# A change to a kernel

A Trainium2 kernel in raw Bass for eight cores. Each change is traced through the code before it is run; then its result is given, and at the end why.

## The inputs

From the reference program:

~~~python
kernel_name = 'mk_prb_d1_jaxref_1024_09bb2d'
def setup_inputs(seed: int = 0):
    np.random.seed(seed)
    _w = jnp.asarray
    def _L0_attn_setup():
        import jax, jax.numpy as jnp
        from jax import lax
        import numpy as np
        import math
        EMBED_DIM = 1024
        NUM_HEADS = 16
        REDUCTION = 2
        key = jax.random.key(seed)
        ks = jax.random.split(key, 11)
        B, N, C = (2, 4096, EMBED_DIM)
        s = 1.0 / math.sqrt(C)
        return {'x': jax.random.normal(ks[0], (B, N, C), jnp.float32), 'q_w': jax.random.normal(ks[1], (C, C), jnp.float32) * s, 'q_b': jax.random.normal(ks[2], (C,), jnp.float32) * s, 'k_w': jax.random.normal(ks[3], (C, C), jnp.float32) * s, 'k_b': jax.random.normal(ks[4], (C,), jnp.float32) * s, 'v_w': jax.random.normal(ks[5], (C, C), jnp.float32) * s, 'v_b': jax.random.normal(ks[6], (C,), jnp.float32) * s, 'conv_w': jax.random.normal(ks[7], (C, 1, 3), jnp.float32) * 0.5, 'conv_b': jax.random.normal(ks[8], (C,), jnp.float32) * 0.1, 'out_w': jax.random.normal(ks[9], (C, C), jnp.float32) * s, 'out_b': jax.random.normal(ks[10], (C,), jnp.float32) * s}
    _L0_attn_in = _L0_attn_setup()
    def _L0_ffn_setup():
        import jax, jax.numpy as jnp
        import numpy as np
        H = 1024
        I = 4096
        E = 4
        LN_EPS = 1e-12
        def _layer_norm(x, gamma, beta, eps=LN_EPS):
            mu = jnp.mean(x, axis=-1, keepdims=True)
            var = jnp.mean(jnp.square(x - mu), axis=-1, keepdims=True)
            return (x - mu) * jax.lax.rsqrt(var + eps) * gamma + beta
        key = jax.random.key(seed)
        ks = jax.random.split(key, 8)
        B, S = (4, 512)
        scale = 0.02
        return {'hidden_states': jax.random.normal(ks[0], (B, S, H), jnp.float32), 'W_router': jax.random.normal(ks[1], (H, E), jnp.float32) * scale, 'W1': jax.random.normal(ks[2], (E, H, I), jnp.float32) * scale, 'b1': jax.random.normal(ks[3], (E, I), jnp.float32) * scale, 'Wo': jax.random.normal(ks[4], (I, H), jnp.float32) * scale, 'bo': jax.random.normal(ks[5], (H,), jnp.float32) * scale, 'ln_gamma': jnp.ones((H,), jnp.float32), 'ln_beta': jnp.zeros((H,), jnp.float32)}
    _L0_ffn_in = _L0_ffn_setup()
    _d = {
        "L0_attn_x": _L0_attn_in["x"],
        "L0_attn_q_w": _L0_attn_in["q_w"],
        "L0_attn_q_b": _L0_attn_in["q_b"],
        "L0_attn_k_w": _L0_attn_in["k_w"],
        "L0_attn_k_b": _L0_attn_in["k_b"],
        "L0_attn_v_w": _L0_attn_in["v_w"],
        "L0_attn_v_b": _L0_attn_in["v_b"],
        "L0_attn_conv_w": _L0_attn_in["conv_w"],
        "L0_attn_conv_b": _L0_attn_in["conv_b"],
        "L0_attn_out_w": _L0_attn_in["out_w"],
        "L0_attn_out_b": _L0_attn_in["out_b"],
        "L0_ffn_W_router": _L0_ffn_in["W_router"],
        "L0_ffn_W1": _L0_ffn_in["W1"],
        "L0_ffn_b1": _L0_ffn_in["b1"],
        "L0_ffn_Wo": _L0_ffn_in["Wo"],
        "L0_ffn_bo": _L0_ffn_in["bo"],
        "L0_ffn_ln_gamma": _L0_ffn_in["ln_gamma"],
        "L0_ffn_ln_beta": _L0_ffn_in["ln_beta"],
    }
    _x0 = _d["L0_attn_x"]
    _d["L0_attn_x"] = jax.random.normal(jax.random.fold_in(jax.random.key(seed), 1), (16, 2048, 1024), dtype=_x0.dtype)
    del _x0
    return _d
~~~

## The kernel

This version passes the check below. Parts that the changes do not touch are left out, as marked.

~~~python
import numpy as np
import contextlib
import concourse.bass as bass
import concourse.mybir as mybir
from concourse.bass_utils import run_bass_kernel_spmd
F32 = mybir.dt.float32
BF16 = mybir.dt.bfloat16
I32 = mybir.dt.int32
U8 = mybir.dt.uint8
AF = mybir.ActivationFunctionType
ALU = mybir.AluOpType
AX = mybir.AxisListType
N_CORES = 8
D = 1024
CC = 8
NE = 4
NIS = 8
NH = 16
# ... lines 19 to 27 left out
class Emitter:
    def __init__(self):
        self.ops = {e: [] for e in ENGS}
    def emit(self, eng, fn, waits=(), incs=()):
        ws = tuple((s, v) for (s, v) in waits if v and v > 0)
        for s, k in incs:
            s.n += k
        self.ops[eng].append((fn, ws, tuple(incs)))
    def run(self, eng_name, eng):
        for fn, waits, incs in self.ops[eng_name]:
# ... lines 38 to 42 left out
def pack_inputs(inputs):
# ... lines 44 to 57 left out
    d["wr"] = f(wr.reshape(CC, 128, NE).transpose(1, 0, 2).reshape(128, CC * NE))
    w1 = np.asarray(inputs["L0_ffn_W1"], np.float32)
    d["w1"] = f(w1.reshape(NE, CC, 128, NIS, 512).transpose(0, 3, 2, 1, 4)
                .reshape(NE * NIS, 128, CC * 512))
    b1 = np.asarray(inputs["L0_ffn_b1"], np.float32)
    d["b1"] = f(b1.reshape(NE, 32, 128).transpose(0, 2, 1).reshape(NE * 128, 32))
    wo = np.asarray(inputs["L0_ffn_Wo"], np.float32)
    d["wo"] = f(wo.reshape(NIS, 4, 128, D).transpose(0, 2, 1, 3).reshape(NIS, 128, 4 * D))
# ... lines 66 to 75 left out
def build_nc(seq=2048, nb=2, debug=False):
    NT = seq // 128
    KEYS = seq // 2
    NKC = KEYS // 128
    NKB = max(1, KEYS // 512)
    NQB = seq // 512
    NTB = NQB
    XCOL = seq + 8
    nc = bass.Bass("TRN2", target_bir_lowering=False)
    x_d = nc.dram_tensor("x", [nb * seq, D], F32, kind="ExternalInput").ap()
    out_d = nc.dram_tensor("out", [nb * seq, D], F32, kind="ExternalOutput").ap()
    qwT_d = nc.dram_tensor("qwT", [128, CC * D], F32, kind="ExternalInput").ap()
    kwT_d = nc.dram_tensor("kwT", [128, CC * D], F32, kind="ExternalInput").ap()
    vwT_d = nc.dram_tensor("vwT", [128, CC * D], F32, kind="ExternalInput").ap()
    owT_d = nc.dram_tensor("owT", [128, CC * D], F32, kind="ExternalInput").ap()
    qb_d = nc.dram_tensor("qb", [128, CC], F32, kind="ExternalInput").ap()
    kb_d = nc.dram_tensor("kb", [128, CC], F32, kind="ExternalInput").ap()
    convw_d = nc.dram_tensor("convw", [128, CC * 3], F32, kind="ExternalInput").ap()
    convb_d = nc.dram_tensor("convb", [128, CC], F32, kind="ExternalInput").ap()
    wr_d = nc.dram_tensor("wr", [128, CC * NE], F32, kind="ExternalInput").ap()
    w1_d = nc.dram_tensor("w1", [NE * NIS, 128, CC * 512], F32, kind="ExternalInput").ap()
# ... lines 97 to 103 stand in the diff
    perm_d = nc.dram_tensor("perm_d", [n_slots, 1], I32, kind="Internal").ap()
    tri_d = nc.dram_tensor("tri", [128, 128], F32, kind="ExternalInput").ap()
    eye_d = nc.dram_tensor("eye", [128, 128], F32, kind="ExternalInput").ap()
    st = contextlib.ExitStack()
    def sb(name, shape, dt):
        return st.enter_context(nc.sbuf_tensor(name, shape, dt))
# ... lines 110 to 120 stand in the diff
    sWo = [mksem(f"sWo{i}") for i in range(NIS)]
    sB1 = [mksem(f"sB1_{i}") for i in range(2)]
    sXG = [mksem(f"sXG{i}") for i in range(2)]
    sXA = [mksem(f"sXA{i}") for i in range(2)]
    sYO = [mksem(f"sYO{i}") for i in range(2)]
    sRT, sRT2, sRT3 = mksem("sRT"), mksem("sRT2"), mksem("sRT3")
    sT = mksem("sT")
    sSC = mksem("sSC")
    sV = mksem("sV")
    sG = mksem("sG")
    E = Emitter()
# ... lines 132 to 137 left out
    perm = sb("perm", [128, n_slots // 128], I32)
    convw_sb = sb("convw_sb", [128, CC * 3], F32)
    convb_sb = sb("convb_sb", [128, CC], F32)
    wr_f = sb("wr_f", [128, CC * NE], F32)
    vb_bf = sb("vb_bf", [1, D], BF16)
    eye_bf = sb("eye_bf", [128, 128], BF16)
    onesq_bf = sb("onesq_bf", [128, 128], BF16)
    murstd = sb("murstd", [128, 2 * nb * NT], F32)
    masks_all = sb("masks_all", [128, nb * NT * NE], F32)
# ... lines 147 to 149 left out
    arena_ctx = contextlib.ExitStack()
    xnT = arena_ctx.enter_context(nc.sbuf_tensor("xnT", [128, CC, XCOL], BF16))
    arena = arena_ctx.enter_context(nc.sbuf_tensor("arena", [128, 6 * D], F32))
# ... lines 153 to 157 left out
    mark = {
# ... lines 159 to 167 left out
    def barrier(extra=()):
        t, sc, v = sT.n, sSC.n, sV.n
        for eng in ENGS:
            w = []
            if eng != "tensor":
                w.append((sT, t))
            if eng != "scalar":
                w.append((sSC, sc))
            if eng != "vector":
                w.append((sV, v))
            w += list(extra)
            E.emit(eng, None, waits=w)
    def startup():
        sctx = contextlib.ExitStack()
        for dst, src in [(eye_f, eye_d), (qb_sb, qb_d), (kb_sb, kb_d),
                         (convw_sb, convw_d), (convb_sb, convb_d), (wr_f, wr_d)]:
            E.emit("gpsimd", lambda g, d_=dst, s_=src: g.dma_start(d_[:, :], s_[:, :]),
                   incs=[(sCONST, 16)])
        E.emit("gpsimd", lambda g: g.dma_start(vb_bf[:, :], rows_d[4:5, :]), incs=[(sCONST, 16)])
        E.emit("gpsimd", lambda g: g.dma_start(eye_bf[:, :], eye_d[:, :]), incs=[(sCONST, 16)])
        ld_consts = sCONST.n
        mark["consts"] = ld_consts
        E.emit("vector", lambda v: v.memset(onesq_bf[:, :], 1.0))
        E.emit("vector", lambda v: v.memset(ones_f[:, :], 1.0))
        E.emit("vector", lambda v: v.memset(ones_bf[:, :], 1.0))
        E.emit("vector", lambda v: v.memset(xnT[:, :, 0:8], 0.0))
        E.emit("vector", lambda v: v.memset(cst[:, 0:1], LN1_EPS))
        E.emit("vector", lambda v: v.memset(cst[:, 1:2], LN2_EPS), incs=[(sV, 1)])
        mark["ones_v"] = sV.n
# ... lines 197 to 229 stand in the diff
        ptr0 = ctxA.enter_context(nc.psum_tensor(f"psA_tr0_{b}", [128, 128], F32))
        ptr1 = ctxA.enter_context(nc.psum_tensor(f"psA_tr1_{b}", [128, 128], F32))
        ps_r = ctxA.enter_context(nc.psum_tensor(f"psA_r_{b}", [128, 2 * NE], F32))
        xnT32 = ctxA.enter_context(nc.sbuf_tensor(f"xnT32_{b}", [128, CC, 128], F32))
        dump_t = ctxA.enter_context(nc.sbuf_tensor(f"dumpA_{b}", [128, D], F32))
        ptr = [ptr0, ptr1]
        m_masks_prev = 0
        m_masks_par = [0, 0]
        m_evac = [0] * (2 * CC)
        NTOT = nb * NT
        xsl = [arena[:, 0:2 * D], arena[:, 4 * D:6 * D]]
        xn = arena[:, 2 * D:4 * D]
# ... lines 242 to 255 left out
        def emit_load(k):
            par = k % 2
            g0 = b * NT + 2 * k
            E.emit("sync", lambda s, g_=g0, p_=par: s.dma_start(
                xsl[p_].rearrange("p (a d) -> p a d", a=2),
                x_d[g_ * 128:(g_ + 2) * 128, :].rearrange("(a p) d -> p a d", p=128)),
                waits=[(sV, m_xslot_free[par]), (sV, mark["arena_fin"]),
# ... lines 263 to 265 left out
        def emit_accums(k):
            par = k % 2
            so = 8 * par
            xb = xsl[par]
            for a in range(2):
                w0 = ([(sX[par], loads[k]), (sV, m_stats_free[par]),
                       (sV, mark["arena_fin"] if k < 2 else 0),
                       (sT, mark["xnT_free"] if k < 2 else 0)]
# ... lines 274 to 278 left out
                E.emit("scalar", lambda s, xb_=xb, a_=a, so_=so: s.activation(
                    dump_t[:, :], xb_[:, a_ * D:(a_ + 1) * D], AF.Square,
                    accum_out=stats[:, so_ + 2 + a_:so_ + 3 + a_]),
                    waits=[(sSC, sSC.n)], incs=[(sSC, 1)])
            ms0s[k] = sSC.n
        def emit_smalls_lnexp(k):
            par = k % 2
            so = 8 * par
            g0 = b * NT + 2 * k
            E.emit("vector", lambda v, so_=so, g_=g0: v.tensor_scalar(
                murstd[:, g_:g_ + 2], stats[:, so_:so_ + 2], 1.0 / D, None, op0=ALU.mult),
# ... lines 290 to 296 left out
            E.emit("vector", lambda v, so_=so, g_=g0: v.tensor_tensor(
                stats[:, so_ + 6:so_ + 8], murstd[:, g_:g_ + 2], murstd[:, g_:g_ + 2],
# ... lines 299 to 310 left out
            E.emit("scalar", lambda s, so_=so, g_=g0: s.activation(
                murstd[:, NTOT + g_:NTOT + g_ + 2], stats[:, so_ + 6:so_ + 8],
# ... lines 313 to 315 left out
        def emit_xn(k):
            par = k % 2
            g0 = b * NT + 2 * k
            xb = xsl[par]
            for a in range(2):
                E.emit("vector", lambda v, xb_=xb, a_=a, g_=g0 + a: v.tensor_scalar(
                    xn[:, a_ * D:(a_ + 1) * D], xb_[:, a_ * D:(a_ + 1) * D],
                    murstd[:, g_:g_ + 1], murstd[:, NTOT + g_:NTOT + g_ + 1],
                    op0=ALU.subtract, op1=ALU.mult),
# ... lines 325 to 336 stand in the diff
            t0 = 2 * k
            m_router_prev2 = 0
            last_tr = 0
            for a in range(2):
                t = t0 + a
                for cc in range(CC):
                    ci = a * CC + cc
                    tp = ci % 2
                    E.emit("tensor", lambda t_, cc_=cc, tp_=tp, a_=a: t_.transpose(
                        ptr[tp_][:, :], xn[:, a_ * D + cc_ * 128:a_ * D + (cc_ + 1) * 128],
                        eye_f[:, :]),
                        waits=[(sV, mxns[k]), (sV, m_evacV[ci - 2]),
                               (sT, mark["xnT_free"] if (k == 0 and ci == 0) else 0)],
# ... lines 350 to 352 left out
                    E.emit("vector", lambda v, cc_=cc, tp_=tp: v.tensor_copy(
                        xnT32[:, cc_, :], ptr[tp_][:, :]),
# ... lines 355 to 358 left out
                    E.emit("scalar", lambda s, cc_=cc, t_=t: s.copy(
                        xnT[:, cc_, 8 + t_ * 128:8 + (t_ + 1) * 128], xnT32[:, cc_, :]),
                        waits=[(sV, m_evacV[ci]),
                               (sT, mark["xnT_free"] if (k == 0 and ci == 0) else 0)],
                        incs=[(sSC, 1)])
                    m_evacS[ci] = sSC.n
                for cc in range(CC):
                    ci = a * CC + cc
                    w = [(sV, m_evacV[ci])]
                    if cc == 0:
                        w.append((sV, m_lgt_prev[0]))
                    E.emit("tensor", lambda t_, cc_=cc, a_=a, f_=(cc == 0), l_=(cc == CC - 1):
                           t_.matmul(ps_r[:, 4 * a_:4 * a_ + 4], xnT32[:, cc_, :],
                                     wr_f[:, cc_ * NE:(cc_ + 1) * NE], start=f_, stop=l_),
                           waits=w, incs=[(sT, 1)] if cc == CC - 1 else ())
# ... lines 374 to 381 left out
        def emit_masks(k):
# ... lines 383 to 385 left out
            g0 = b * NT + 2 * k
            mo = NE * g0
            mprev = 0
            for e in range(NE):
                js = [j for j in range(NE) if j != e]
                ops = [ALU.is_gt if j < e else ALU.is_ge for j in js]
                w0 = [(sV, mlgts[k]), (sV, mprev), (sSC, ms2s[k])]
                if k == 0 and e == 0:
                    w0.append((sT, mark["masksT_free"]))
                E.emit("vector", lambda v, e_=e, mo_=mo, j_=js[0], o_=ops[0]: v.tensor_tensor(
                    masks_all[:, mo_ + e_:mo_ + e_ + 5:4], lgt[:, e_:e_ + 5:4],
                    lgt[:, j_:j_ + 5:4], op=o_),
                    waits=w0)
                E.emit("vector", lambda v, e_=e, so_=so, j_=js[1], o_=ops[1]: v.tensor_tensor(
                    stats[:, so_ + 4:so_ + 6], lgt[:, e_:e_ + 5:4],
                    lgt[:, j_:j_ + 5:4], op=o_))
                E.emit("vector", lambda v, e_=e, so_=so, j_=js[2], o_=ops[2]: v.tensor_tensor(
                    stats[:, so_ + 6:so_ + 8], lgt[:, e_:e_ + 5:4],
                    lgt[:, j_:j_ + 5:4], op=o_),
# ... lines 405 to 418 left out
        for kpair in range(NP):
            if kpair == 0:
                emit_load(0)
                emit_accums(0)
            emit_smalls_lnexp(kpair)
            if kpair + 1 < NP:
                emit_load(kpair + 1)
                emit_accums(kpair + 1)
            emit_xn(kpair)
# ... lines 428 to 441 stand in the diff
        v_sb = ctx.enter_context(nc.sbuf_tensor(f"v{b}", [128, NKC, NH, 65], BF16))
        wslot = ctx.enter_context(nc.sbuf_tensor(f"wslot{b}", [128, CC * D], BF16))
# ... lines 444 to 450 stand in the diff
            return sQW.n
        m_conv = 0
        for cc in range(CC):
            t1 = xnT[:, cc, 7:7 + 2 * (KEYS - 1) + 1:2]
            t2 = xnT[:, cc, 8:8 + 2 * (KEYS - 1) + 1:2]
            t3 = xnT[:, cc, 9:9 + 2 * (KEYS - 1) + 1:2]
            E.emit("vector", lambda v, t_=t1, cc_=cc: v.tensor_scalar(
                ar_fa[:, 0:KEYS], t_, convw_sb[:, 3 * cc_:3 * cc_ + 1], None, op0=ALU.mult),
                waits=[(sSC, m_A), (sV, mark["arena_fin"]), (sV, m_conv)],
                incs=[(sV, 1)])
            mvc = sV.n
            E.emit("vector", lambda v, t_=t2, cc_=cc: v.scalar_tensor_tensor(
                ar_fb[:, 0:KEYS], t_, convw_sb[:, 3 * cc_ + 1:3 * cc_ + 2], ar_fa[:, 0:KEYS],
                op0=ALU.mult, op1=ALU.add),
                waits=[(sV, mvc)], incs=[(sV, 1)])
            mvc = sV.n
            E.emit("vector", lambda v, t_=t3, cc_=cc: v.scalar_tensor_tensor(
                ar_fa[:, 0:KEYS], t_, convw_sb[:, 3 * cc_ + 2:3 * cc_ + 3], ar_fb[:, 0:KEYS],
                op0=ALU.mult, op1=ALU.add),
                waits=[(sV, mvc)], incs=[(sV, 1)])
            mvc = sV.n
            E.emit("vector", lambda v, cc_=cc: v.tensor_scalar(
                xdT[:, cc_, :], ar_fa[:, 0:KEYS], convb_sb[:, cc_:cc_ + 1], None, op0=ALU.add),
# ... lines 474 to 476 left out
        with (nc.psum_tensor(f"psC0{b}", [128, 512], F32) as pc0,
              nc.psum_tensor(f"psC1{b}", [128, 512], F32) as pc1):
# ... lines 479 to 482 left out
            for oc in range(CC):
                for tb in range(NQB):
                    pp = kmm % 2
                    kmm += 1
                    for cc in range(CC):
                        w = [(sQW, mq), (sSC, m_A), (sSC, m_ev[pp])] if cc == 0 else []
                        E.emit("tensor", lambda t_, oc_=oc, tb_=tb, cc_=cc, pp_=pp: t_.matmul(
# ... lines 490 to 493 left out
                            waits=w, incs=[(sT, 1)] if cc == CC - 1 else ())
# ... lines 495 to 502 left out
            for oc in range(CC):
                for kb in range(NKB):
# ... lines 505 to 507 left out
                    for cc in range(CC):
                        w = [(sQW, mk_), (sV, m_conv_all), (sSC, m_ev[pp])] if cc == 0 else []
                        E.emit("tensor", lambda t_, oc_=oc, kb_=kb, cc_=cc, pp_=pp, kl=klen:
# ... lines 511 to 514 left out
                               waits=w, incs=[(sT, 1)] if cc == CC - 1 else ())
# ... lines 516 to 523 left out
            E.emit("vector", lambda v: v.memset(v_sb[:, :, :, 64:65], 1.0),
                   waits=[(sV, mark["attn_free"])], incs=[(sV, 1)])
# ... lines 526 to 561 left out
        with (nc.psum_tensor(f"psS0{b}", [128, 1024], F32) as ps_s0,
              nc.psum_tensor(f"psS1{b}", [128, 1024], F32) as ps_s1,
              nc.psum_tensor(f"psOT0{b}", [128, 512], F32) as ps_ot0,
              nc.psum_tensor(f"psOT1{b}", [128, 512], F32) as ps_ot1,
              nc.psum_tensor(f"psOT2{b}", [128, 512], F32) as ps_ot2,
              nc.psum_tensor(f"psBC{b}", [128, 512], F32) as ps_bc):
# ... lines 568 to 602 left out
            def sigma_recip(pend):
                (pqb, ph_), pr = pend
                sl = (pqb * NH + ph_) % 2
                E.emit("vector", lambda v, r_=pr, sl_=sl: v.reciprocal(
                    rrows[sl_], ring[r_][64:65, :]),
                    waits=[(sT, m_ot[(pqb, ph_)]), (sT, m_bcpar[sl])], incs=[(sV, 1)])
                m_recip[(pqb, ph_)] = sV.n
            def sigma_rest(pend):
                nonlocal m_rcbc, m_otp_free
                (pqb, ph_), pr = pend
                sl = (pqb * NH + ph_) % 2
# ... lines 614 to 631 left out
            def load_xt(gt):
                px = gt % 2
                E.emit("sync", lambda s, gt_=gt, px_=px: s.dma_start(
                    ar_xbuf[px_], x_d[b * seq + gt_ * 128:b * seq + (gt_ + 1) * 128, :]),
                    waits=[(sV, m_xt_done.get(gt - 2, 0))], incs=[(sX[px], 16)])
# ... lines 637 to 679 left out
            for qb in range(NQB):
                for h in range(NH):
                    hp_, hh = h // 2, h % 2
                    eoff = (h % 2) * NKC * 512
                    for pair in range(NKC // 2):
# ... lines 685 to 689 left out
                        for j in range(2):
                            w = []
                            if j == 0:
                                if gp >= 2:
                                    w.append((sSC, pair_exp[gp - 2]))
                                else:
                                    w.append((sSC, m_kqv_sc))
                                    w.append((sV, m_v_done))
                            E.emit("tensor", lambda t_, hp2=hp_, hh2=hh, p_=pair, qb_=qb, par_=spar, j_=j:
                                   t_.matmul(ps_s[par_][:, j_ * 512:(j_ + 1) * 512],
                                             kT[64 * hh2:64 * (hh2 + 1), hp2,
                                                (2 * p_ + j_) * 128:(2 * p_ + j_ + 1) * 128],
# ... lines 702 to 710 left out
                            waits=we, incs=[(sSC, 1)])
                        m_exp[((qb, h), pair)] = sSC.n
                        pair_exp[gp] = sSC.n
                    if pend is not None:
                        sigma_recip(pend)
                    if pend2 is not None:
                        sigma_rest(pend2)
                        if pend2[0][1] == NH - 1:
# ... lines 719 to 732 stand in the diff
    TILE = 256
    NJ = (NTOK + NE * (TILE - 1)) // TILE
    NSL = NJ * (TILE // 128)
    NW1SLOT = 6
    def route():
        barrier()
        ctx = contextlib.ExitStack()
        def rsb(name, shape, dt=F32):
            return ctx.enter_context(nc.sbuf_tensor("rt_" + name, shape, dt))
        NTT = nb * NT
        NM = NTT * NE
# ... lines 744 to 748 left out
        cnt = rsb("cnt", [128, 4 * NE])
        cnti = rsb("cnti", [128, NE], I32)
# ... lines 751 to 754 left out
        zero = rsb("zero", [128, D])
        jio = rsb("jio", [1, NJ], I32)
        jf = rsb("jf", [1, 3 * NJ])
        pp = ctx.enter_context(nc.psum_tensor("rt_ps", [128, NM], F32))
        pt = ctx.enter_context(nc.psum_tensor("rt_pt", [128, NM], F32))
        def dve(fn, waits=()):
            E.emit("vector", fn, waits=list(waits) + [(sV, sV.n)], incs=[(sV, 1)])
# ... lines 762 to 767 left out
        E.emit("gpsimd", lambda g: g.iota(jio[:, :], [[1, NJ]], base=0, channel_multiplier=0),
               incs=[(sG, 1)])
        m_jio = (sG, sG.n)
        dve(lambda v: v.memset(onesf[:, :], 1.0))
        dve(lambda v: v.memset(fill[:, :], NTOK))
        m_fill = dve(lambda v: v.memset(zero[:, :], 0.0))
        E.emit("sync", lambda s: s.dma_start(perm_d.rearrange("(p t) o -> p (t o)", p=128), fill[:, :]),
               waits=[m_fill], incs=[(sRT2, 16)])
        E.emit("sync", lambda s: s.dma_start(xn_d[NTOK:NTOK + 128, :], zero[:, :]),
# ... lines 777 to 782 stand in the diff
        E.emit("tensor", lambda t: t.matmul(pt[:, :], onesf[:, :], masks_all[:, :], start=True, stop=True),
               waits=[m_fill], incs=[(sT, 1)])
        m_pt = (sT, sT.n)
        dve(lambda v: v.tensor_copy(pre[:, :], pp[:, :]), [m_pt])
        dve(lambda v: v.tensor_copy(tot[:, :], pt[:, :]))
        dve(lambda v: v.tensor_copy(cum[0][:, :], tot[:, :]))
        cur, sh = 0, 1
        while sh < NTT:
            w = sh * NE
            dve(lambda v, a=cur, w_=w: v.tensor_copy(cum[1 - a][:, 0:w_], cum[a][:, 0:w_]))
            dve(lambda v, a=cur, w_=w: v.tensor_tensor(
                cum[1 - a][:, w_:], cum[a][:, w_:], cum[a][:, 0:NM - w_], op=ALU.add))
            cur, sh = 1 - cur, 2 * sh
        inc = cum[cur]
        last = NM - NE
        SH = TILE.bit_length() - 1
        dve(lambda v: v.tensor_scalar(cnt[:, 0:NE], inc[:, last:NM], float(TILE - 1), None, op0=ALU.add))
        dve(lambda v: v.tensor_copy(cnti[:, :], cnt[:, 0:NE]))
        dve(lambda v: v.tensor_scalar(cnti[:, :], cnti[:, :], SH, None, op0=ALU.arith_shift_right))
        dve(lambda v: v.tensor_copy(cnt[:, NE:2 * NE], cnti[:, :]))
        dve(lambda v: v.memset(cnt[:, 2 * NE:2 * NE + 1], 0.0))
        for e in range(1, NE):
            dve(lambda v, e_=e: v.tensor_tensor(
                cnt[:, 2 * NE + e_:2 * NE + e_ + 1], cnt[:, 2 * NE + e_ - 1:2 * NE + e_],
                cnt[:, NE + e_ - 1:NE + e_], op=ALU.add))
        dve(lambda v: v.tensor_scalar(cnt[:, 3 * NE:4 * NE], cnt[:, 2 * NE:3 * NE], float(TILE), None, op0=ALU.mult))
        dve(lambda v: v.tensor_tensor(pre[:, :], pre[:, :], inc[:, :], op=ALU.add))
        dve(lambda v: v.tensor_tensor(pre[:, :], pre[:, :], tot[:, :], op=ALU.subtract))
        for e in range(NE):
            dve(lambda v, e_=e: v.tensor_scalar(
                pre[:, e_:NM:NE], pre[:, e_:NM:NE], cnt[:, 3 * NE + e_:3 * NE + e_ + 1], None, op0=ALU.add))
        dve(lambda v: v.tensor_tensor(pre[:, :], pre[:, :], masks_all[:, :], op=ALU.mult))
        dve(lambda v: v.tensor_reduce(posf[:, 0:NTT], pre.rearrange("p (t e) -> p t e", e=NE), axis=AX.X, op=ALU.add))
# ... lines 816 to 819 left out
        dve(lambda v: v.tensor_tensor(posf[:, 2 * NTT:3 * NTT], posf[:, 2 * NTT:3 * NTT], posf[:, 0:NTT], op=ALU.add))
        dve(lambda v: v.tensor_scalar(posf[:, 2 * NTT:3 * NTT], posf[:, 2 * NTT:3 * NTT], float(NSL), None, op0=ALU.mult))
        dve(lambda v: v.tensor_tensor(posf[:, 2 * NTT:3 * NTT], posf[:, 2 * NTT:3 * NTT], posf[:, NTT:2 * NTT], op=ALU.add))
        m_adr = dve(lambda v: v.tensor_copy(posi[:, 0:NTT], posf[:, 2 * NTT:3 * NTT]))
        dve(lambda v: v.tensor_copy(jf[:, 0:NJ], jio[:, :]), [m_jio])
        dve(lambda v: v.tensor_scalar(jf[:, NJ:2 * NJ], jf[:, 0:NJ], cnt[0:1, 2 * NE + 1:2 * NE + 2], None, op0=ALU.is_ge))
        for e in range(2, NE):
            dve(lambda v, e_=e: v.tensor_scalar(
                jf[:, 2 * NJ:3 * NJ], jf[:, 0:NJ], cnt[0:1, 2 * NE + e_:2 * NE + e_ + 1], None, op0=ALU.is_ge))
            dve(lambda v: v.tensor_tensor(jf[:, NJ:2 * NJ], jf[:, NJ:2 * NJ], jf[:, 2 * NJ:3 * NJ], op=ALU.add))
        mark["texp"] = dve(lambda v: v.tensor_copy(texp[:, :], jf[:, NJ:2 * NJ]))
        for t in range(NTT):
            E.emit("gpsimd", lambda g, t_=t: g.indirect_dma_start(
                perm_d[:, :], bass.IndirectOffsetOnAxis(posi[:, t_:t_ + 1], 0), tok[:, t_:t_ + 1], None),
                waits=[m_adr, m_tok, m_filled] if t == 0 else [], incs=[(sRT3, 16)])
        E.emit("sync", lambda s: s.dma_start(perm[:, :], perm_d.rearrange("(p t) o -> p (t o)", p=128)),
               waits=[(sRT3, sRT3.n)], incs=[(sRT, 16)])
        mark["perm"] = (sRT, sRT.n)
# ... lines 838 to 845 stand in the diff
            return ctx.enter_context(nc.sbuf_tensor("ff_" + name, shape, dt))
# ... lines 847 to 853 stand in the diff
        xa = fsb("xa", [128, 2, D], F32)
        b1t = fsb("b1t", [128, 2, 32], F32)
        gam = fsb("gam", [128, D], F32)
        bet = fsb("bet", [128, D], F32)
        bo = fsb("bo", [128, D], F32)
        mv = fsb("mv", [128, 2, 2], F32)
        bst = fsb("bst", [128, 2, 12], F32)
        rsd = fsb("rsd", [128, 4], F32)
        mhalf = fsb("mhalf", [128, 2], F32)
        py = ctx.enter_context(nc.psum_tensor("ff_py", [128, 4, 512], F32))
        pu = [ctx.enter_context(nc.psum_tensor(f"ff_pu{i}", [128, 2, TILE], F32)) for i in range(3)]
        ptr = ctx.enter_context(nc.psum_tensor("ff_pt", [128, CC, 128], BF16))
        def row_bc(i):
            return rows_d[i:i + 1, :].broadcast_to([128, D])
        E.emit("sync", lambda s: s.dma_start(gam[:, :], row_bc(0)), incs=[(sROW, 16)])
        E.emit("sync", lambda s: s.dma_start(bet[:, :], row_bc(1)), incs=[(sROW, 16)])
        E.emit("sync", lambda s: s.dma_start(bo[:, :], row_bc(3)), incs=[(sROW, 16)])
        E.emit("sync", lambda s: s.dma_start(xa[:, 0, :], row_bc(2)), incs=[(sROW, 16)])
        m_rows = (sROW, sROW.n)
        E.emit("vector", lambda v: v.tensor_tensor(bet[:, :], bet[:, :], xa[:, 0, :], op=ALU.add),
               waits=[m_rows], incs=[(sV, 1)])
        m_bet = (sV, sV.n)
# ... lines 876 to 883 stand in the diff
        pu_free = [None, None, None]
        def by_expert(s, table, base, rows, step):
            q = s.alloc_register()
            s.reg_mul(q, ereg[0], step)
            s.reg_add(q, q, base)
            at = s.snap(q, donate=True, min_val=base, max_val=(NE - 1) * step + base)
            view = table[0:rows, :]
            return q, bass.AP(tensor=view.tensor, offset=at, ap=view.ap)
# ... lines 892 to 899 left out
            return s.reg_load(ereg[0], texp[0:1, j:j + 1])
        def load_w1(k):
            j, i = divmod(k, NIS)
            sl = k % NW1SLOT
            if i == 0:
                E.emit("sync", lambda s, j_=j: read_expert(s, j_), waits=[mark["texp"]] if j == 0 else [])
                E.emit("sync", lambda s, j_=j: dyn_load(
                    s, b1t[:, j_ % 2, :].bitcast(U8), b1_d.bitcast(U8), 0, 128 * 128),
# ... lines 908 to 914 stand in the diff
        def gather_x(j):
            for a in range(2):
                E.emit("gpsimd", lambda g, j_=j, a_=a: g.indirect_dma_start(
                    xr[:, j_ % 2, a_, :], None, xn_d[:, :],
                    bass.IndirectOffsetOnAxis(perm[:, 2 * j_ + a_:2 * j_ + a_ + 1], 0)),
                    waits=[xr_free[(j - 2, a)]] if j >= 2 else [], incs=[(sXG[j % 2], 16)])
            xr_ld[j] = (sXG[j % 2], sXG[j % 2].n)
        def gather_a(j, a):
            w = [xa_free[(j - 1, a)]] if j >= 1 else [m_bet]
            E.emit("gpsimd", lambda g, j_=j, a_=a: g.indirect_dma_start(
                xa[:, a_, :], None, xa_d[:, :],
# ... lines 926 to 956 stand in the diff
                r = upg[0] % 3
                upg[0] += 1
                w = [w1_ld[k], tev[(j, 1)]] if h == 0 else []
                if pu_free[r]:
                    w.append(pu_free[r])
                for q in range(2):
                    ic = 2 * h + q
                    for cc in range(CC):
                        E.emit("tensor", lambda t, r_=r, q_=q, ic_=ic, c=cc, j_=j, sl=k % NW1SLOT: t.matmul(
                            pu[r_][:, q_, :], w1[:, sl, c * 512 + ic_ * 128:c * 512 + (ic_ + 1) * 128],
                            xg[:, j_ % 2, c, :], start=(c == 0), stop=(c == CC - 1)),
                            waits=w if (q == 0 and cc == 0) else [],
                            incs=[(sT, 1)] if (q == 1 and cc == CC - 1) else [])
                m = (sT, sT.n)
                u_done[(j, i)] = m
                for q in range(2):
                    ic = 2 * h + q
                    w = [m] if q == 0 else []
                    if q == 0 and h == 0:
                        w.append(b1_ld[j])
                        if k >= 3:
                            w.append(d_done[divmod(k - 3, NIS)])
                    E.emit("scalar", lambda s, r_=r, q_=q, ic_=ic, i_=i, j_=j, k_=k: s.activation(
                        it[:, k_ % 3, ic_, :], pu[r_][:, q_, :], AF.Gelu,
                        bias=b1t[:, j_ % 2, i_ * 4 + ic_:i_ * 4 + ic_ + 1]),
                        waits=w, incs=[(sSC, 1)] if q == 1 else [])
                gel[(j, i, h)] = (sSC, sSC.n)
                pu_free[r] = (sSC, sSC.n)
            if k + NW1SLOT < NJ * NIS:
                load_w1(k + NW1SLOT)
        def down(j, i):
            k = j * NIS + i
            for a in range(2):
                for oh in range(2):
                    for ic in range(4):
                        w = []
                        if a == 0 and oh == 0 and ic == 0:
                            w = [gel[(j, i, 1)]]
                            if j == 0:
                                w.append(wo_ld[i])
                        if i == 0 and ic == 0 and j >= 1:
                            w.append(yev[(j - 1, a, oh)])
                        E.emit("tensor", lambda t, a_=a, o=oh, ic_=ic, i_=i, k_=k: t.matmul(
                            py[:, 2 * a_ + o, :], it[:, k_ % 3, ic_, a_ * 128:(a_ + 1) * 128],
                            wo[:, i_, ic_ * D + o * 512:ic_ * D + (o + 1) * 512],
                            start=(i_ == 0 and ic_ == 0), stop=(i_ == NIS - 1 and ic_ == 3)),
                            waits=w, incs=[(sT, 1)] if (a == 1 and oh == 1 and ic == 3) else [])
            d_done[(j, i)] = (sT, sT.n)
        def finish(j):
            p = j % 2
            def v1(fn, waits=()):
                E.emit("vector", fn, waits=waits, incs=[(sV, 1)])
                return (sV, sV.n)
            for a in range(2):
                for oh in range(2):
                    w = [d_done[(j, NIS - 1)], m_rows] if (a == 0 and oh == 0) else []
                    if j >= 2 and oh == 0:
                        w.append((sYO[p], sc_out[(j - 2, a)]))
                    yev[(j, a, oh)] = v1(lambda v, a_=a, o=oh, p_=p: v.tensor_tensor(
                        yb[:, p_, a_, o * 512:(o + 1) * 512], py[:, 2 * a_ + o, :],
                        bo[:, o * 512:(o + 1) * 512], op=ALU.add), w)
# ... lines 1018 to 1024 stand in the diff
                        bst[:, a_, 6 * q_:6 * q_ + 6], y_[:, q_ * 512:(q_ + 1) * 512]), [m])
                m = v1(lambda v, a_=a: v.bn_aggr(mv[:, a_, :], bst[:, a_, :]), [(sV, sV.n)])
                m = v1(lambda v, a_=a: v.tensor_scalar(rsd[:, a_:a_ + 1], mv[:, a_, 1:2], LN2_EPS, None, op0=ALU.add), [m])
                E.emit("gpsimd", lambda g, a_=a: g.tensor_tensor(
                    rsd[:, 2 + a_:3 + a_], rsd[:, a_:a_ + 1], mhalf[:, a_:a_ + 1], op=ALU.pow),
                    waits=[m, m_half], incs=[(sG, 1)])
                rs[a] = (sG, sG.n)
            for a in range(2):
                y = yb[:, p, a, :]
                m = v1(lambda v, y_=y, a_=a: v.tensor_scalar(
                    y_, y_, mv[:, a_, 0:1], rsd[:, 2 + a_:3 + a_], op0=ALU.subtract, op1=ALU.mult), [rs[a]])
                m = v1(lambda v, y_=y: v.tensor_tensor(y_, y_, gam[:, :], op=ALU.mult), [m])
                m = v1(lambda v, y_=y: v.tensor_tensor(y_, y_, bet[:, :], op=ALU.add), [m])
                m = v1(lambda v, y_=y, a_=a: v.tensor_tensor(y_, y_, xa[:, a_, :], op=ALU.add), [m, xa_ld[(j, a)]])
                xa_free[(j, a)] = m
                E.emit("gpsimd", lambda g, y_=y, j_=j, a_=a: g.indirect_dma_start(
                    out_d[:, :], bass.IndirectOffsetOnAxis(perm[:, 2 * j_ + a_:2 * j_ + a_ + 1], 0), y_, None,
                    bounds_check=NTOK - 1, oob_is_err=False), waits=[m], incs=[(sYO[p], 16)])
                sc_out[(j, a)] = sYO[p].n
                if j + 1 < NJ:
                    gather_a(j + 1, a)
# ... lines 1046 to 1063 stand in the diff
                if i == 0 and j >= 1:
                    down(j - 1, NIS - 1)
# ... lines 1066 to 1082 stand in the diff
    E.emit("sync", None, waits=[(sYO[0], sYO[0].n), (sYO[1], sYO[1].n)])
    with nc.Block() as blk:
        blk.sync(lambda e: E.run("sync", e))
        blk.scalar(lambda e: E.run("scalar", e))
        blk.vector(lambda e: E.run("vector", e))
        blk.tensor(lambda e: E.run("tensor", e))
        blk.gpsimd(lambda e: E.run("gpsimd", e))
    st.close()
    nc.finalize()
    return nc
def kernel(**inputs):
    x = np.asarray(inputs["L0_attn_x"], dtype=np.float32)
    seq = int(x.shape[1])
    nb = x.shape[0] // N_CORES
    packed = pack_inputs(inputs)
    nc = build_nc(seq=seq, nb=nb)
    in_maps = []
    for c in range(N_CORES):
        m = dict(packed)
        m["x"] = np.ascontiguousarray(x[c * nb:(c + 1) * nb].reshape(nb * seq, D))
        in_maps.append(m)
    res = run_bass_kernel_spmd(nc, in_maps, core_ids=list(range(N_CORES)))
    outs = [np.asarray(res.results[c]["out"]).reshape(nb, seq, D) for c in range(N_CORES)]
# ... lines 1106 to 1109 left out
~~~

## The check

Each version is built for the chip and then run in the instruction-level simulator with its race detector on. The run must end, and the outputs must be finite and agree with the reference within bounds. A version can fail by a data race, a semaphore race, a deadlock, NaN or inf, wrong values, a read of memory that it has not written, or a refusal by the build. The simulator fills memory that was never written with NaN and refuses most reads of bytes that still belong to an earlier tile.

## Change 1, to the kernel above

~~~diff
--- before.py
+++ after.py
@@ -97,7 +97,8 @@
     b1_d = nc.dram_tensor("b1", [NE * 128, 32], F32, kind="ExternalInput").ap()
     wo_d = nc.dram_tensor("wo", [NIS, 128, 4 * D], F32, kind="ExternalInput").ap()
     rows_d = nc.dram_tensor("rows", [5, D], F32, kind="ExternalInput").ap()
-    scrW1 = nc.dram_tensor("scrW1", [NE * NIS * 128, CC * 1024], U8, kind="Internal").ap()
+    scrW1 = nc.dram_tensor("scrW1", [NE * NIS * 128, CC * 512], BF16, kind="Internal").ap()
+    xnb_d = nc.dram_tensor("xnb_d", [nb * seq + 128, D], BF16, kind="Internal").ap()
     xn_d = nc.dram_tensor("xn_d", [nb * seq + 128, D], F32, kind="Internal").ap()
     xa_d = nc.dram_tensor("xa_d", [nb * seq + 128, D], F32, kind="Internal").ap()
     n_slots = (nb * seq + NE * 255) // 256 * 256
@@ -110,11 +111,12 @@
     def mksem(name):
         return Sem(st.enter_context(nc.semaphore(name)), name)
     sCONST = mksem("sCONST")
-    sCAST = [mksem(f"sCAST{i}") for i in range(2)]
-    sCSTO = [mksem(f"sCSTO{i}") for i in range(2)]
+    sCAST = mksem("sCAST")
     sQW = mksem("sQW")
     sX = [mksem(f"sX{i}") for i in range(2)]
     sXN = [mksem("sXN")]
+    sXNB = mksem("sXNB")
+    sXB = [mksem(f"sXB{i}") for i in range(3)]
     sROW = mksem("sROW")
     sOU = [mksem(f"sOU{i}") for i in range(2)]
     sW1 = [mksem(f"sW1_{i}") for i in range(6)]
@@ -197,33 +199,16 @@
         sctx.close()
         return (0, 0)
     n_scr_total = startup()
-    cast_ctx = contextlib.ExitStack()
-    cslot = cast_ctx.enter_context(nc.sbuf_tensor("castslot", [128, 2, 1024], BF16))
-    mark["scr_pieces"] = {}
-    cast_state = {"chain": [(sCSTO[0], 0), (sCSTO[1], 0)], "idx": 0, "ops": []}
-    for piece in range(NE * NIS):
-        for half in range(4):
-            sl = half % 2
-            srcap = w1_d[piece, :, half * 1024:(half + 1) * 1024]
-            dstap = scrW1[piece * 128:(piece + 1) * 128, half * 2048:(half + 1) * 2048]
-            cast_state["ops"].append((piece, sl, srcap, dstap))
-    def drain_cast(k):
-        ops, chain = cast_state["ops"], cast_state["chain"]
+    cast_state = {"idx": 0}
+    def drain_cast(k, after=()):
         for _ in range(k):
-            if cast_state["idx"] >= len(ops):
+            piece = cast_state["idx"]
+            if piece >= NE * NIS:
                 return
-            piece, sl, srcap, dstap = ops[cast_state["idx"]]
             cast_state["idx"] += 1
-            E.emit("gpsimd", lambda g, sl_=sl, s_=srcap: g.dma_start(
-                cslot[:, sl_, :], s_),
-                waits=[chain[sl], (sCONST, mark["consts"])], incs=[(sCAST[sl], 16)])
-            mld = sCAST[sl].n
-            E.emit("sync", lambda s, sl_=sl, d_=dstap: s.dma_start(
-                d_, cslot[:, sl_, :].bitcast(U8)),
-                waits=[(sCAST[sl], mld)], incs=[(sCSTO[sl], 16)])
-            chain[sl] = (sCSTO[sl], sCSTO[sl].n)
-            if cast_state["idx"] % 4 == 0:
-                mark["scr_pieces"][piece] = (chain[0], chain[1])
+            E.emit("gpsimd", lambda g, p_=piece: g.dma_start(
+                scrW1[p_ * 128:(p_ + 1) * 128, :], w1_d[p_, :, :]),
+                waits=list(after), incs=[(sCAST, 16)])
     def phaseA(b):
         barrier(extra=[(sCONST, mark["consts"])])
         ctxA = contextlib.ExitStack()
@@ -325,12 +310,16 @@
                     waits=[(sSC, ms2s[k]) if a == 0 else (sV, 0),
                            (sT, trd.get(k - 1, 0)) if a == 0 else (sV, 0),
                            (sV, mark["arena_fin"] if k < 2 else 0),
-                           (sXN[0], sXN[0].n)],
+                           (sXN[0], sXN[0].n), (sXNB, sXNB.n)],
                     incs=[(sV, 1)])
             E.emit("sync", lambda s, g_=g0: s.dma_start(
                 xn_d[g_ * 128:(g_ + 2) * 128, :].rearrange("(a p) d -> p a d", p=128),
                 xn.rearrange("p (a d) -> p a d", a=2)),
                 waits=[(sV, sV.n)], incs=[(sXN[0], 16)])
+            E.emit("gpsimd", lambda g, g_=g0: g.dma_start(
+                xnb_d[g_ * 128:(g_ + 2) * 128, :].rearrange("(a p) d -> p a d", p=128),
+                xn.rearrange("p (a d) -> p a d", a=2)),
+                waits=[(sV, sV.n)], incs=[(sXNB, 16)])
             mxns[k] = sV.n
             m_xslot_free[par] = mxns[k]
         def emit_tr(k):
@@ -428,14 +417,12 @@
             if kpair >= 1:
                 emit_masks(kpair - 1)
             emit_tr(kpair)
-            if b == 0:
-                drain_cast(3)
         emit_masks(NP - 1)
         ctxA.close()
         mark["A_sc"] = sSC.n
         mark["A_v"] = sV.n
     def phaseC(b, n_scr_total):
-        barrier(extra=[(sXN[0], sXN[0].n)])
+        barrier(extra=[(sXN[0], sXN[0].n), (sXNB, sXNB.n)])
         ctx = contextlib.ExitStack()
         qT = ctx.enter_context(nc.sbuf_tensor(f"qT{b}", [128, CC, seq], BF16))
         kT = ctx.enter_context(nc.sbuf_tensor(f"kT{b}", [128, CC, KEYS], BF16))
@@ -444,7 +431,6 @@
         ctx2 = contextlib.ExitStack()
         xdT = ctx2.enter_context(nc.sbuf_tensor(f"xdT{b}", [128, CC, KEYS], BF16))
         m_A = mark["A_sc"]
-        dc = drain_cast if b == 0 else (lambda k: None)
         def load_w(src):
             E.emit("gpsimd", lambda g_, s_=src: g_.dma_start(wslot[:, :], s_[:, :]),
                    waits=[(sT, mark["wslot"])], incs=[(sQW, 16)])
@@ -719,14 +705,14 @@
                             emit_outproj(pend2[0][0])
                     pend2 = pend
                     pend = ((qb, h), take_slot())
-                    dc(3)
+                    if h % 4 == 1:
+                        drain_cast(1, after=[(sT, sT.n)])
             for pair in range(NKC // 2):
                 emit_ot_pair(pend, pair)
             sigma_recip(pend)
             sigma_rest(pend2)
             sigma_rest(pend)
             emit_outproj(NQB - 1)
-            dc(100000)
             mark["wslot"] = sT.n
         ctx.close()
     NTOK = nb * seq
@@ -777,6 +763,9 @@
                waits=[m_fill], incs=[(sRT2, 16)])
         E.emit("sync", lambda s: s.dma_start(xa_d[NTOK:NTOK + 128, :], zero[:, :]),
                waits=[m_fill], incs=[(sRT2, 16)])
+        E.emit("sync", lambda s: s.dma_start(
+            xnb_d[NTOK:NTOK + 128, :], zero[:, 0:D // 2].bitcast(BF16)),
+            waits=[m_fill], incs=[(sRT2, 16)])
         m_filled = (sRT2, sRT2.n)
         E.emit("tensor", lambda t: t.matmul(pp[:, :], tri[:, :], masks_all[:, :], start=True, stop=True),
                waits=[m_tri, (sV, mark["A_v"])], incs=[(sT, 1)])
@@ -838,8 +827,7 @@
         E.emit("vector", None, waits=[mark["perm"]])
         ctx.close()
     def ffn():
-        barrier(extra=[mark["perm"], (sCAST[0], sCAST[0].n), (sCAST[1], sCAST[1].n),
-                       (sCSTO[0], sCSTO[0].n), (sCSTO[1], sCSTO[1].n),
+        barrier(extra=[mark["perm"], (sCAST, sCAST.n), (sXNB, sXNB.n),
                        (sXN[0], sXN[0].n), (sOU[0], sOU[0].n), (sOU[1], sOU[1].n)])
         ctx = contextlib.ExitStack()
         def fsb(name, shape, dt):
@@ -847,7 +835,7 @@
         wo = fsb("wo", [128, NIS, 4 * D], BF16)
         w1 = fsb("w1", [128, NW1SLOT, CC * 512], BF16)
         xr = fsb("xr", [128, 2, 2, D], F32)
-        xb = fsb("xb", [128, 2, D], BF16)
+        xb = fsb("xb", [128, 3, 2, D], BF16)
         xg = fsb("xg", [128, 2, CC, TILE], BF16)
         it = fsb("it", [128, 3, 4, TILE], BF16)
         yb = fsb("yb", [128, 2, 2, D], F32)
@@ -876,8 +864,8 @@
         E.emit("vector", lambda v: v.memset(mhalf[:, :], -0.5), incs=[(sV, 1)])
         m_half = (sV, sV.n)
         u_done, d_done, t_done = {}, {}, {}
-        tev, gel, cast, yev, xr_free, xa_free, rs = {}, {}, {}, {}, {}, {}, {}
-        w1_ld, b1_ld, xr_ld, xa_ld = {}, {}, {}, {}
+        tev, gel, yev, xr_free, xa_free, rs = {}, {}, {}, {}, {}, {}
+        w1_ld, b1_ld, xr_ld, xa_ld, xb_ld = {}, {}, {}, {}, {}
         ereg = {}
         wo_ld = {}
         upg = [0]
@@ -908,7 +896,7 @@
                     waits=[gel[(j - 2, NIS - 1, 1)]] if j >= 2 else [], incs=[(sB1[j % 2], 16)])
                 b1_ld[j] = (sB1[j % 2], sB1[j % 2].n)
             E.emit("sync", lambda s, i_=i, sl_=sl: dyn_load(
-                s, w1[:, sl_, :].bitcast(U8), scrW1, i_ * 128 * CC * 1024, NIS * 128 * CC * 1024),
+                s, w1[:, sl_, :].bitcast(U8), scrW1.bitcast(U8), i_ * 128 * CC * 1024, NIS * 128 * CC * 1024),
                 waits=[u_done[divmod(k - NW1SLOT, NIS)]] if k >= NW1SLOT else [],
                 incs=[(sW1[sl], 16)])
             w1_ld[k] = (sW1[sl], sW1[sl].n)
@@ -926,31 +914,29 @@
                 bass.IndirectOffsetOnAxis(perm[:, 2 * j_ + a_:2 * j_ + a_ + 1], 0)),
                 waits=w, incs=[(sXA[a], 16)])
             xa_ld[(j, a)] = (sXA[a], sXA[a].n)
-        def cast_x(j):
+        def gather_b(j):
             for a in range(2):
-                w = [xr_ld[j]] if a == 0 else []
-                if j >= 1:
-                    w.append(t_done[(j - 1, a)])
-                E.emit("vector", lambda v, j_=j, a_=a: v.tensor_copy(xb[:, a_, :], xr[:, j_ % 2, a_, :]),
-                       waits=w, incs=[(sV, 1)])
-                cast[(j, a)] = (sV, sV.n)
-        def transpose_x(j):
-            for a in range(2):
-                w = [cast[(j, a)]]
-                prev = tev.get((j, 0)) if a == 1 else tev.get((j - 1, 1))
-                if prev:
-                    w.append(prev)
-                for cc in range(CC):
-                    E.emit("tensor", lambda t, a_=a, c=cc: t.transpose(
-                        ptr[:, c, :], xb[:, a_, c * 128:(c + 1) * 128], eye_bf[:, :]),
-                        waits=w if cc == 0 else [], incs=[(sT, 1)] if cc == CC - 1 else [])
-                t_done[(j, a)] = (sT, sT.n)
-                w = [t_done[(j, a)]]
-                if j >= 2:
-                    w.append(u_done[(j - 2, NIS - 1)])
-                E.emit("vector", lambda v, j_=j, a_=a: v.tensor_copy(
-                    xg[:, j_ % 2, :, a_ * 128:(a_ + 1) * 128], ptr[:, :, :]), waits=w, incs=[(sV, 1)])
-                tev[(j, a)] = (sV, sV.n)
+                E.emit("gpsimd", lambda g, j_=j, a_=a: g.indirect_dma_start(
+                    xb[:, j_ % 3, a_, :], None, xnb_d[:, :],
+                    bass.IndirectOffsetOnAxis(perm[:, 2 * j_ + a_:2 * j_ + a_ + 1], 0)),
+                    waits=[t_done[(j - 3, a)]] if j >= 3 else [], incs=[(sXB[j % 3], 16)])
+            xb_ld[j] = (sXB[j % 3], sXB[j % 3].n)
+        def transpose_x(j, a):
+            w = [xb_ld[j]]
+            prev = tev.get((j, 0)) if a == 1 else tev.get((j - 1, 1))
+            if prev:
+                w.append(prev)
+            for cc in range(CC):
+                E.emit("tensor", lambda t, j_=j, a_=a, c=cc: t.transpose(
+                    ptr[:, c, :], xb[:, j_ % 3, a_, c * 128:(c + 1) * 128], eye_bf[:, :]),
+                    waits=w if cc == 0 else [], incs=[(sT, 1)] if cc == CC - 1 else [])
+            t_done[(j, a)] = (sT, sT.n)
+            w = [t_done[(j, a)]]
+            if j >= 2:
+                w.append(u_done[(j - 2, NIS - 1)])
+            E.emit("vector", lambda v, j_=j, a_=a: v.tensor_copy(
+                xg[:, j_ % 2, :, a_ * 128:(a_ + 1) * 128], ptr[:, :, :]), waits=w, incs=[(sV, 1)])
+            tev[(j, a)] = (sV, sV.n)
         def up(j, i):
             k = j * NIS + i
             for h in range(2):
@@ -1018,7 +1004,7 @@
             for a in range(2):
                 y = yb[:, p, a, :]
                 x = xr[:, p, a, :]
-                m = v1(lambda v, y_=y, x_=x: v.tensor_tensor(y_, y_, x_, op=ALU.add), [yev[(j, a, 1)]])
+                m = v1(lambda v, y_=y, x_=x: v.tensor_tensor(y_, y_, x_, op=ALU.add), [yev[(j, a, 1)], xr_ld[j]])
                 xr_free[(j, a)] = m
                 for q in range(2):
                     v1(lambda v, y_=y, a_=a, q_=q: v.bn_stats(
@@ -1046,18 +1032,19 @@
             if j + 2 < NJ:
                 gather_x(j + 2)
         sc_out = {}
-        gather_x(0)
+        for j in range(3):
+            gather_b(j)
         for k in range(NW1SLOT):
             load_w1(k)
         for i in range(NIS):
             E.emit("gpsimd", lambda g, i_=i: g.dma_start(wo[:, i_, :], wo_d[i_, :, :]), incs=[(sWo[i], 16)])
             wo_ld[i] = (sWo[i], sWo[i].n)
-            if i == 0:
-                gather_x(1)
+            if i < 2:
+                gather_x(i)
+                gather_a(0, i)
         for a in range(2):
-            gather_a(0, a)
-        cast_x(0)
-        transpose_x(0)
+            transpose_x(0, a)
+        gather_b(3)
         for j in range(NJ):
             for i in range(NIS):
                 up(j, i)
@@ -1066,17 +1053,16 @@
                     finish(j - 1)
                 elif i >= 1:
                     down(j, i - 1)
-                if i == 4 and j + 1 < NJ:
-                    cast_x(j + 1)
-                    transpose_x(j + 1)
+                if i in (4, 6) and j + 1 < NJ:
+                    transpose_x(j + 1, (i - 4) // 2)
+                if i == 6 and j + 4 < NJ:
+                    gather_b(j + 4)
         down(NJ - 1, NIS - 1)
         finish(NJ - 1)
         ctx.close()
     for b in range(nb):
         phaseA(b)
         phaseC(b, n_scr_total)
-        if b == 0:
-            cast_ctx.close()
     arena_ctx.close()
     route()
     ffn()
~~~

### Trace

1. Hunks in diff order.
- `scrW1` becomes BF16 `[4096, 4096]`; `xnb_d` is a new BF16 `[4224, 1024]` DRAM table.
- `sCAST` becomes one semaphore, `sCSTO` goes, and `sXNB` and `sXB[0..2]` arrive.
- `castslot` goes; `drain_cast` is now one DRAM-to-DRAM cast DMA per piece.
- `emit_xn` waits on `sXNB` and adds a gpsimd store of `xn` into `xnb_d`.
- The phase A drains go, the phase C barrier adds `sXNB`, and phase C drains one piece when `h % 4 == 1`.
- `route` zeroes the tail of `xnb_d`; the `ffn` barrier lists `sCAST` and `sXNB`.
- `xb` grows to `[128, 3, 2, D]`; `load_w1` bitcasts `scrW1`; `cast_x` gives way to `gather_b`; `transpose_x` takes `a`.
- `finish` waits on `xr_ld[j]`; the prologue and main loop are reordered; `cast_ctx.close()` goes.

2. Are all 32 W1 pieces cast? nb = 16/8 = 2 and NQB = 2048/512 = 4. Heads 1, 5, 9, 13 give 4 calls per `qb`, so 16 per batch and 32 in total. `NE * NIS` is 32. Batch 0 writes pieces 0..15 and batch 1 writes 16..31. The removed `dc(100000)` had guaranteed completeness, but the counts now match exactly. This depends on seq = 2048 and nb = 2, which the inputs fix.

3. Is the layout unchanged? Previously quarter `half` filled bytes `half*2048` to `(half+1)*2048` of an 8192-byte row with 1024 BF16 values. Now one row is 4096 BF16 values, also 8192 bytes. `load_w1` passes `scrW1.bitcast(U8)` with base `i*128*8192` and expert step `8*128*8192`; the row is `(e*8+i)*128`, as `piece` orders it. `b1_d.bitcast(U8)` already takes the same route through `dyn_load`. The body of `dyn_load` is left out, but its table argument keeps the same shape and dtype as the old U8 `scrW1`.

4. Is the cast DMA legal and ordered? FP32 to BF16 during DMA belongs to GpSimd per the Trainium skill's DMA page, and the issuer is gpsimd. Shapes are both `[128, 4096]`. `sCAST` is shared by DMAs in flight, where an intermediate value would prove nothing by that page, but the only printed wait is `(sCAST, sCAST.n)` = 512 in the `ffn` barrier, the full sum. Every engine waits there, including sync, which issues the W1 reads. `after=[(sT, sT.n)]` names tensor work already emitted, so no backward cycle forms. The source is an input and needs no producer wait.

5. The new reader of `xn`. For pair 0 the vector writes both halves, the last with an `sV` increment, and the gpsimd store waits `(sV, sV.n)`. For pair 1 both vector writes wait `(sXNB, sXNB.n)` = 16, so the earlier store has finished reading before the overwrite. Only one `sXNB` DMA is in flight at a time: store 1 waits for vector work that waited for store 0. Pair 7 of batch 0 leaves `sXNB` at 128, and `barrier(extra=[..., (sXNB, sXNB.n)])` holds every phase C writer of the arena. Batch 1 ends at 256. Both sides of the DMA are `p a d` with partitions leading on SBUF, as the dim 0 rule asks.

6. Who writes every `xnb_d` row? Rows 0..4095 come from 2 batches × 8 pairs × 256. Slots without a token hold NTOK = 4096 from `fill`, so row 4096 is gathered. The new store writes rows 4096..4223 from `zero[:, 0:512].bitcast(BF16)`, which is `[128, 1024]`. It precedes `m_filled = (sRT2, sRT2.n)`, so the mark includes it, and the first gpsimd scatter in `route` waits `m_filled`. The later gathers sit on the same issuing engine after that wait. The real rows are covered by `sXNB` in the `ffn` barrier.

7. SBUF in `ffn`, per partition: `wo` 65536, `w1` 49152, `xr` 16384, `xb` 12288, `xg` 8192, `it` 6144, `yb` 16384, `xa` 8192, `b1t` 256, three rows 12288, small tiles 136. That is 194952 bytes. The printed persistent tiles add 3736 (`perm` 152, `vb_bf` 2048, `masks_all` 512 and the rest), giving 198688. The Trainium skill's SBUF page leaves about 208 KiB. The remainder is about 14,100 bytes for the few declarations left out; `eye_f`, `qb_sb` and `kb_sb` would be small. The arena and `xnT` are closed by `arena_ctx.close()` before `route`. The 8 KiB growth has room, although the total is not fully printed.

8. The `xb` ring. NJ = (4096+1020)//256 = 19. `gather_b` 0, 1, 2 fill slots 0, 1, 2 without a wait. `gather_b(3)` waits `t_done[(0,a)]`, already defined by `transpose_x(0, a)`. At j=0, i=6, `transpose_x(1,1)` precedes `gather_b(4)`, which waits `t_done[(1,a)]`, slot 1. At j=8 `gather_b(12)` waits `t_done[(9,a)]`, slot 0. The last is `gather_b(18)` at j=14. Every j from 0 to 18 is gathered once.

9. Can a wait on `sXB` be met by the wrong increments? `xb_ld[0]` is `(sXB[0], 32)`, and both gathers of j=0 total 32. The next increments come from `gather_b(3)`, after `t_done[(0,0)]`, itself after the wait for 32. `transpose_x(0,1)` repeats the wait for 32 while the value may already be rising to 48. Is that unsafe? Tensor passed the same threshold in `transpose_x(0,0)`, and the gather for a=1 of j=3 separately waits `t_done[(0,1)]`. The threshold proves the original 32 either way.

10. `ptr` and `xg`. `ptr` is 8×128 BF16, 2048 bytes, one bank; `py` takes 4 and `pu` 3, eight in all. `transpose_x(j+1,0)` waits `tev[(j,1)]` and `transpose_x(j+1,1)` waits `tev[(j+1,0)]`, so PE and Vector alternate on that bank. The evacuation into `xg[(j+1)%2]` waits `u_done[(j-1,7)]`. `up(j+1,0)` waits `tev[(j+1,1)]`, which on the same vector counter implies the earlier half.

11. The removed `cast_x` carried the only printed `xr_ld` wait. `xr` is now first read in `finish`, which waits `xr_ld[j]` for each `a`. `gather_x(j+2)` waits `xr_free[(j,a)]`, set at those reads, and no other printed reader of `xr` remains. The a=1 repeat of the threshold is safe: vector has already passed it, and the next `gather_x` follows both reads.

12. Deadlock by queue order: on gpsimd, `gather_b(j+4)` waits for `t_done[(j+1,1)]`, ahead of the `pow` of `finish(j)`. That transpose needs `gather_b(j+1)`, issued three trips before, and `tev[(j+1,0)]`, whose vector copy follows `finish(j-1)` and precedes `finish(j)`. The `pow` steps of `finish(j-1)` are already ahead on gpsimd. No cycle. In the prologue `gather_a(0,0)` waits `m_bet`, which needs only the sync row loads. W1 reloads still wait `u_done` of earlier work.

13. The weighing finds no fault. The riskiest new access is the concurrent gpsimd read of `xn`, closed by `(sXN[0], sXN[0].n), (sXNB, sXNB.n)` on the next overwrite and by the phase C barrier. The remaining doubt lies in undeclared small tiles and any left-out use of removed names. The forecast is a pass.

Verdict before the run: it passes the check (chance of passing: 88 in 100).

### Result

The version passed the check. It also gave the right result on a Trainium2 chip.

## Why change 1 passed

A near version failed with a data race:

~~~text
RaceCondition: Single-core race (core 0)
READ(ff_xr) without proper synchronization with prior op WRITE(ff_xr) that updates sXG0 to 48, but this READ only waited on sXG0 >= 32. The prior op is SDMA packets on SWDGE queue 0 (qPoolDynamic) engines 0,1,2,3,4,5,6,7,8,9,10,11,12,13,14,15 (#124 on engine 0).
Prior Instruction I-25846 :  PL DMACopy out=[dt.float32@ff_xr_set:[[4096, 128], [1, 1024]]] in=[dt.float32@xn_d_set:[[1024, 4224], [1, 1024]], dt.int32@perm_set+4:[[38, 128], [1, 1]], R[Pool_last_index]] queue=qPoolDynamic mode=Copy oob_is_err=True cce_op=AluOpType.bypass single_packet=False ant_dge_precooked=False  update:S[sXG0]+=16
[cut]
~~~

From that version to this one:

~~~diff
--- before.py
+++ after.py
@@ -1005,5 +1005,5 @@
                 y = yb[:, p, a, :]
                 x = xr[:, p, a, :]
-                m = v1(lambda v, y_=y, x_=x: v.tensor_tensor(y_, y_, x_, op=ALU.add), [yev[(j, a, 1)]])
+                m = v1(lambda v, y_=y, x_=x: v.tensor_tensor(y_, y_, x_, op=ALU.add), [yev[(j, a, 1)], xr_ld[j]])
                 xr_free[(j, a)] = m
                 for q in range(2):
~~~

The riskiest removal is `cast_x`. Its `w = [xr_ld[j]] if a == 0 else []` made Vector wait for the gathers into `xr` before the first read. `finish(j)` reads the same tile later on Vector, so it was covered too. Tensor now takes its operand from `xb` under `xb_ld[j]`, and that wait says nothing about the `xr` load of tile j.

The near version lacks only `xr_ld[j]` on the residual add. Its message names a WRITE of `ff_xr` that brings `sXG0` to 48, with `perm_set+4`. Since `perm` is indexed by `2 * j_ + a_`, that is the gather for j=2, a=0. On `sXG[0]`, j=0 accounts for 32 and j=2 for 48 and 64. The read knew only 32. It is likely the add in `finish(2)`, as the reader's instruction is cut; how it came to know 32 is not shown.

`[yev[(j, a, 1)], xr_ld[j]]` demands 64 there. Reuse is closed in the other direction by `waits=[xr_free[(j - 2, a)]]`. The deciding rule is in the message and the Trainium skill's DMA page: once a DMA's full semaphore increment has arrived, its data has landed, and here the read knew only the count before that increment. This version also gave the right result on a chip.

The trace in hindsight. The forecast was right. Step 11 decided it: it saw that the removed `cast_x` held the only printed `xr_ld` wait and closed the read with the new one. Step 13 instead named `xn` as the riskiest access.

Step 12 is false in "`m_bet`, which needs only the sync row loads": `m_bet` is `(sV, sV.n)` after a Vector `tensor_tensor` that waits `m_rows`. That add waits on nothing from gpsimd, so no cycle follows.

The other counts hold on recount: 32 pieces and 512 on `sCAST`, 128 and 256 on `sXNB`, 19 tiles, eight banks, 194952 + 3736 = 198688 bytes. Step 7 rested on left-out declarations and step 3 on the unseen `dyn_load` body; the pass settles both for these shapes.

To carry over. When a change removes a compute step that was the first reader of a DMA-filled tile, find every later reader on that engine that relied on its wait, and check that each is now covered by a wait for the full load count.
